# A change to a kernel

A Trainium2 kernel in raw Bass for eight cores. Each change is traced through the code before it is run; then its result is given, and at the end why.

## The inputs

The reference program's inputs, by name, type and shape, before any split over the cores:

~~~text
L0_attn_a_x: float32 [2, 2048, 256]
L0_attn_a_wq: float32 [256, 48]
L0_attn_a_wk: float32 [256, 48]
L0_attn_a_wv: float32 [256, 256]
L0_attn_a_wo: float32 [256, 256]
L0_attn_a_head_dirs: float32 [16, 3]
L0_attn_a_scale: float32 [1]
L0_attn_b_w_qkv: float32 [768, 256]
L0_attn_b_b_qkv: float32 [768]
L0_attn_b_w_out: float32 [256, 256]
L0_attn_b_b_out: float32 [256]
L0_ffn_router_w: float32 [256, 8]
L0_ffn_router_b: float32 [8]
L0_ffn_expert_w: float32 [8, 256, 256]
L0_ffn_expert_b: float32 [8, 256]
~~~

## The kernel

This version passes the check below. Parts that the changes do not touch are left out, as marked.

~~~python
from contextlib import ExitStack
import numpy as np
import concourse.bass as bass
from concourse import mybir
F32 = mybir.dt.float32
BF16 = mybir.dt.bfloat16
ALU = mybir.AluOpType
ACT = mybir.ActivationFunctionType
AX = mybir.AxisListType.X
ds = bass.ds
P = 128
N_CORES = 8
B, T, C, H = 2, 2048, 256, 16
HD = C // H
KC = C // P
NT = T // P
CH = 4
NCH = NT // CH
# ... lines 19 to 23 left out
CHUNK_STEPS = 3
# ... lines 25 to 37 left out
PAIRS = NT // 2
BY_PE = (5, 7, 9, 11, 13, 15)
PSC = 3
# ... lines 41 to 48 left out
def hybrid_kernel(nc, io):
    with ExitStack() as whole:
        def sb(name, shape, dt=F32, ctx=whole):
            return ctx.enter_context(nc.sbuf_tensor(name, shape, dt))
        def ps(name, shape, dt=F32, ctx=whole):
            return ctx.enter_context(nc.psum_tensor(name, shape, dt))
        VO = sb("VO", [P, H, NT, HD])
        STATS = sb("STATS", [P, 2, NT])
        MEAN, RS = STATS[:, 0, :], STATS[:, 1, :]
        identf = sb("identf", [P, P])
        X = sb("X", [P, NT, C])
        own_out = X[:, CH:CH + OWN_TILES, :]
        parts_a = {s: nc.dram_tensor(f"parts_a_{s}", [H, len(A_TERMS), A_D, T], BF16).ap() for s in "qk"}
        parts_b = {s: nc.dram_tensor(f"parts_b_{s}", [H, 3, HD, T], BF16).ap() for s in "qk"}
# ... lines 63 to 65 left out
        def chunk_stats(link, n, scratch):
# ... lines 67 to 70 left out
            link(last)
# ... lines 72 to 74 left out
            link(last)
            nc.vector.tensor_scalar(MEAN[:, ds(n * CH, CH)], meanvar[:, :, 0], 1.0, None, ALU.mult)
            link(nc.vector.tensor_scalar(RS[:, ds(n * CH, CH)], meanvar[:, :, 1], LN_EPS, None, ALU.add))
# ... lines 78 to 80 left out
        def rstd_stage(name):
            with ExitStack() as ctx:
                rooted = ctx.enter_context(nc.semaphore(name + "_rooted"))
                with nc.Block() as block:
# ... lines 85 to 88 left out
                    def _(dve):
                        dve.wait_ge(rooted, 1)
                        nc.vector.reciprocal(RS[:], RS[:])
        def load_stage():
            with ExitStack() as ctx:
# ... lines 94 to 96 left out
                steps = ctx.enter_context(nc.semaphore("ld_steps"))
# ... lines 98 to 223 left out
        def attention_a_stage():
            units1 = [(i, c, min(c + BANK, (i + 1) * P)) for i in range(NT) for c in range(0, (i + 1) * P, BANK)]
            units2 = [(i, max(i * P, c), c + BANK) for i in range(NT) for c in range(0, T, BANK) if c + BANK > i * P]
            n1, n2 = len(units1), len(units2)
            pt_bufs = 4
            with ExitStack() as ctx:
# ... lines 230 to 236 left out
                vst = [sb(f"aa_vst{i}", [P, NT, 32], ctx=ctx) for i in range(2)]
# ... lines 238 to 240 left out
                pmax = sb("aa_pmax", [P, CH, NT], ctx=ctx)
                negmax = sb("aa_negmax", [P, NT], ctx=ctx)
                mrest = sb("aa_mrest", [P, NT], ctx=ctx)
                mparts = sb("aa_mparts", [P, P], BF16, ctx=ctx)
                zeros = sb("aa_zeros", [P, NT], ctx=ctx)
                word = sb("aa_word", [P, 1], ctx=ctx)
                mrow = sb("aa_mrow", [3 * NT, P], BF16, ctx=ctx)
# ... lines 248 to 274 left out
                with nc.Block() as block:
# ... lines 276 to 310 left out
                    def _(dve):
                        link = Linked(dve, clear_steps)
                        for stack in q1 + k1:
                            nc.vector.memset(stack[:].bitcast(mybir.dt.uint32), 0)
                        for v in vst:
                            link(nc.vector.memset(v[:], 0.0))
                            nc.vector.memset(v[:, :, HD], 1.0)
# ... lines 318 to 323 left out
                        def normalise(head):
                            dve.wait_ge(u_turned, head + 1)
                            nc.vector.reciprocal(rsum[:], u_view[:, :, :, HD]).then_inc(summed, 1)
                            dve.wait_ge(summed, head + 1)
                            nc.vector.tensor_tensor(head_out(head), u_view[:, :, :, 0:HD],
                                                    rsum[:].unsqueeze(3).broadcast_to([P, CH, CH, HD]),
# ... lines 330 to 354 left out
                    def _(pool):
# ... lines 356 to 363 left out
                        def copy_values(head, par):
                            src = VO[:, ds(head, 1), :, :].rearrange("p a t d -> p (a t) d")
                            nc.gpsimd.tensor_copy(vst[par][:, :, 0:HD], src).then_inc(v_copied, 1)
                        def split_max(head):
                            pool.wait_ge(max_steps, head * max_links + max_links)
                            pool.wait_ge(m_turned, head)
                            high, mid, low = (mparts[:, i * NT:(i + 1) * NT] for i in range(3))
# ... lines 371 to 379 left out
                        def step(s, par, half):
                            if has_head(s, 1):
                                if not at_first(s):
                                    pool.wait_ge(pv_done, s * NT)
# ... lines 384 to 389 left out
                    def _(act):
                        def copy_acc(head):
                            act.wait_ge(pv_done, head * NT + NT)
                            act.wait_ge(u_turned, head)
                            nc.scalar.activation(u[:], acc[:], ACT.Copy).then_inc(acc_copied, 1)
                        def copy_max_row(head):
                            act.wait_ge(m_turned, head + 1)
                            act.wait_ge(m_in, head * 16)
                            nc.scalar.activation(mrow[:], psM[0:3 * NT, :], ACT.Copy).then_inc(m_row, 1)
                        copy_max_row(0)
                        def step(s, par, half):
                            for n, (i, c0, c1) in enumerate(units2):
# ... lines 402 to 406 left out
                                if not (at_first(s) and i < pt_bufs):
                                    act.wait_ge(pv_done, s * NT + (i + 1 - pt_bufs))
# ... lines 409 to 414 left out
                    def _(pe):
# ... lines 416 to 439 left out
                        def product(head, par, i):
# ... lines 441 to 445 left out
                            for j in range(CH):
                                mm = times_values(acc, j, vst[par][:, i, :], pt[i % pt_bufs][:], i, (i == 0, i == NT - CH + j))
# ... lines 448 to 463 left out
                        def step(s, par, half):
# ... lines 465 to 491 left out
                            for i in range(NT - LAG, NT):
# ... lines 493 to 496 left out
        def out_project_stage(name, w_name, b_name, load_next, n_chunks):
            with ExitStack() as ctx:
# ... lines 499 to 511 left out
                with nc.Block() as block:
# ... lines 513 to 557 left out
                    def _(dve):
# ... lines 559 to 564 left out
                        def back(c):
                            link = Linked(dve, stat_steps, c * (CHUNK_STEPS + (1 if b_name else 0)))
                            x_chunk = X[:, c * CH:(c + 1) * CH, :]
                            if b_name:
                                link(nc.vector.tensor_tensor(x_chunk, x_chunk, bias[:].unsqueeze(1).broadcast_to([P, CH, C]), ALU.add))
# ... lines 570 to 572 left out
                            chunk_stats(link, c, st)
# ... lines 574 to 594 left out
        def ffn_stage(name, weights, n_chunks, stats_after):
            ew, eb, rw, rb, countdown, w_in = weights
            HALF = NE // 2
            with ExitStack() as ctx:
# ... lines 599 to 628 left out
                with nc.Block() as block:
                    @block.scalar
                    def _(act):
# ... lines 632 to 634 left out
                        def chunk(n, par, more):
# ... lines 636 to 639 left out
                            if more:
# ... lines 641 to 645 left out
                    def _(pe):
# ... lines 647 to 663 left out
                        def chunk(n, par, more):
# ... lines 665 to 681 left out
                            for u in range(3, units):
                                if u == 5 and more:
# ... lines 684 to 689 left out
                    def _(dve):
# ... lines 691 to 695 left out
                        def route(n):
                            link = Linked(dve, router_steps, n * router_links)
                            dve.wait_ge(logits_ready, n + 1)
                            link(nc.vector.tensor_tensor(logit[:], psL, over_tokens(rb[:]), ALU.add))
                            link(nc.vector.tensor_reduce(top[:], logit[:], AX, ALU.max))
                            nc.vector.tensor_tensor(logit[:], logit[:], over_experts(top[:]), ALU.subtract).then_inc(shifted, 1)
                            dve.wait_ge(exped, n + 1)
                            link(nc.vector.tensor_reduce(total[:], prob[:], AX, ALU.add))
                            link(nc.vector.reciprocal(total[:], total[:]))
                            link(nc.vector.tensor_tensor(prob[:], prob[:], over_experts(total[:]), ALU.mult))
                            link(nc.vector.tensor_reduce(top[:], prob[:], AX, ALU.max))
                            link(nc.vector.tensor_tensor(hit[:], prob[:], over_experts(top[:]), ALU.is_equal))
                            link(nc.vector.tensor_tensor(hit[:], hit[:], over_tokens(countdown[:]), ALU.mult))
                            link(nc.vector.tensor_reduce(top[:], hit[:], AX, ALU.max))
                            link(nc.vector.tensor_tensor(hit[:], hit[:], over_experts(top[:]), ALU.is_equal))
                            nc.vector.tensor_tensor(gate[:], hit[:], prob[:], ALU.mult).then_inc(gated, 1)
                            dve.wait_ge(gated, n + 1)
                        def chunk(n, more):
                            route(n)
                            link = Linked(dve, x_steps, n * x_links)
                            for u in range(units):
                                t, half = u // 2, u % 2
                                if u == 2:
                                    dve.wait_ge(bias_ready, n + 1)
                                    x_chunk = X[:, ds(n * CH, CH), :]
                                    link(nc.vector.tensor_tensor(x_chunk, psB[:], x_chunk, ALU.add))
                                dve.wait_ge(e_ready, n * units + (u + 1))
                                x_tile = X[:, ds(n * CH + t, 1), :].rearrange("p a n -> p (a n)")
                                for e in range(HALF):
                                    g = half * HALF + e
                                    link(nc.vector.scalar_tensor_tensor(x_tile, psE[u % 2][:, e, :], gate[:, t, g:g + 1],
                                                                        x_tile, ALU.mult, ALU.add))
                                if u == 3 and more:
                                    normalise(n + 1)
                            if stats_after:
                                chunk_stats(link, n, st)
# ... lines 732 to 734 left out
        def project_b_stage():
            with ExitStack() as ctx:
# ... lines 737 to 761 left out
                with nc.Block() as block:
# ... lines 763 to 821 left out
                                        turn_units(back, back % 2)
                                for t in range(CH):
                                    for k in range(KC):
                                        last = nc.tensor.matmul(psV[:, t, :], xnT[:, k, t * P:(t + 1) * P], w[:, k, 2 * C:3 * C],
                                                                start=(k == 0), stop=(k == KC - 1))
                                last.then_inc(v_ready, 1)
                            else:
                                turn_units(back, back % 2)
                        def turn_units(n, par):
                            pe.wait_ge(unit_ready, n + 1)
                            pe.wait_ge(rested, n)
                            for blk in range(HB):
                                for t in range(CH):
                                    last = nc.tensor.transpose(psR[:, blk, t * P:(t + 1) * P], qk[par][:, t, blk * P:(blk + 1) * P], identf[:])
                            last.then_inc(unit_turned, 1)
                        batches(pe, beside)
                    @block.vector
                    def _(dve):
                        dve.wait_ge(w_in, 32)
                        def beside(front, back):
                            if front is not None:
                                n = front
                                dve.wait_ge(turned, n)
                                for t in range(CH):
                                    normalise_tile(xn[:, t, :], n * CH + t).then_inc(normed, 1)
                            if back is not None:
                                m = back
                                unit_vectors(m, qk[back % 2])
                            if front is not None:
                                dve.wait_ge(unit_turned, max(front - 1, 0))
                                for t in range(CH):
                                    dve.wait_ge(qk_ready, n * CH + (t + 1))
                                    nc.vector.tensor_tensor(qk[front % 2][:, t, :], psQK[t % 2][:], bias[:, 0:2 * C], ALU.add).then_inc(qk_taken, 1)
                            if back is not None:
                                dve.wait_ge(high, m + 1)
                                dve.wait_ge(low, m)
                                nc.vector.tensor_tensor(rest[:], psR[:], part[0][:], ALU.subtract).then_inc(rested, 1)
                            if front is not None:
                                dve.wait_ge(v_ready, n + 1)
                                for t in range(CH):
                                    dst = VO[:, :, front * CH + t, :]
                                    nc.vector.tensor_tensor(dst, psV[:, t, :].rearrange("p (h d) -> p h d", h=H),
                                                            bias[:, 2 * C:].rearrange("p (h d) -> p h d", h=H), ALU.add).then_inc(v_taken, 1)
                        def unit_vectors(n, qk):
                            link = Linked(dve, norm_steps, n * 2)
                            dve.wait_ge(squared, n + 1)
                            dve.wait_ge(unit_ready, n)
                            nc.vector.tensor_reduce(norm[:], square[:].rearrange("p t (h d) -> p (t h) d", d=HD), AX, ALU.add).then_inc(summed, 1)
                            dve.wait_ge(rooted, n + 1)
                            link(nc.vector.tensor_scalar(norm[:], norm[:], 1e-12, None, ALU.max))
                            link(nc.vector.reciprocal(norm[:], norm[:]))
                            qk_heads = qk[:].rearrange("p t (h d) -> p (t h) d", d=HD)
                            nc.vector.tensor_tensor(qk_heads, qk_heads, norm[:].unsqueeze(2).broadcast_to([P, CH * 2 * H, HD]),
                                                    ALU.mult).then_inc(unit_ready, 1)
                        batches(dve, beside)
        def attention_b_stage():
            UNIT = 2 * BANK
            per_tile, per_pair = T // UNIT, 2 * T // UNIT
            n_units = NT * per_tile
            q_runs = [(0, 3), (1, 2), (2, 1)]
            k_runs = [3, 2, 1]
            K1 = HD * sum(terms for _, terms in q_runs)
            K2 = K1 + 1
            bank_parts = [(tile, c) for tile in BY_PE for c in range(0, T, BANK)]
            runs = [tiles for p in range(PAIRS) for tiles in [[i for i in (2 * p, 2 * p + 1) if i not in BY_PE]] if tiles]
            run_of = {i: r for r, tiles in enumerate(runs) for i in tiles}
            run_after = {p: [r for r, tiles in enumerate(runs) if tiles[0] // 2 == p] for p in range(PAIRS)}
            n_runs, n_bank_parts = len(runs), len(bank_parts)
            with ExitStack() as ctx:
                def sem(name):
                    return ctx.enter_context(nc.semaphore("ab_" + name))
                f = sb("ab_f", [P, NT, T], ctx=ctx)
                spare = [X[:, NT // 2 + CH * i:NT // 2 + CH * (i + 1), :].rearrange("p t c -> p (t c)").bitcast(BF16) for i in range(2)]
                qs = [sb("ab_qs", [P, T], BF16, ctx=ctx)[:], spare[0]]
                ks = [sb("ab_ks", [P, T], BF16, ctx=ctx)[:], spare[1]]
                neg = sb("ab_neg", [P, NT, T], mybir.dt.uint8, ctx=ctx)
                two = sb("ab_two", [P, P], mybir.dt.uint8, ctx=ctx)
                minus_one = sb("ab_minus_one", [P, P], BF16, ctx=ctx)
                per_right = sb("ab_per_right", [P, P], ctx=ctx)
                vst = sb("ab_vst", [P, NT, 32], ctx=ctx)
# ... lines 902 to 912 stand in the diff
                cleared, stacks_in = sem("cleared"), [sem("stacks_in0"), sem("stacks_in1")]
                c_ready, c_taken = sem("c_ready"), sem("c_taken")
                neg_ready = sem("neg_ready")
                squared, first_squared = sem("squared"), sem("first_squared")
                rooted, arctaned = sem("rooted"), sem("arctaned")
                halved, part_ready = sem("halved"), sem("part_ready")
                logged, part_logged = sem("logged"), sem("part_logged")
# ... lines 920 to 926 stand in the diff
                    return f[:, n // per_tile, n % per_tile * UNIT:(n % per_tile + 1) * UNIT]
                def flat(first, last):
                    return f[:, first:last + 1, :].rearrange("p a t -> p (a t)")
                with nc.Block() as block:
                    @block.sync
                    def _(sp):
                        def load(head):
                            row = 0
                            for part, terms in q_runs:
                                src = parts_b["q"][head:head + 1, part].broadcast_to([terms, HD, T])
                                sp.dma_start(qs[head % 2][row:row + terms * HD, :], src).then_inc(stacks_in[head % 2], 16)
                                row += terms * HD
                            row = 0
                            for terms in k_runs:
                                src = parts_b["k"][head:head + 1, 0:terms].rearrange("a e d t -> (a e d) t")
                                sp.dma_start(ks[head % 2][row:row + terms * HD, :], src).then_inc(stacks_in[head % 2], 16)
                                row += terms * HD
                        sp.wait_ge(cleared, 2)
                        load(0)
                        load(1)
                        for h in range(2, H):
                            sp.wait_ge(c_ready, number(h - 1, "cosines", 0))
                            load(h)
                    @block.tensor
                    def _(pe):
                        def unit(head, kind, n):
                            if number(head, kind, n) >= PSC:
                                before = n - PSC if n >= PSC else max(m for m in range(n_units) if m % PSC == n) - n_units
                                pe.wait_ge(c_taken, number(head, kind, before) + 1)
                            out = psC[n % PSC]
                            i, q0 = n // per_tile, n % per_tile * UNIT
                            rows = K1 if kind == "cosines" else K2
                            for c in range(0, UNIT, BANK):
                                last = nc.tensor.matmul(out[:, c:c + BANK], ks[head % 2][0:rows, i * P:(i + 1) * P],
                                                        qs[head % 2][0:rows, q0 + c:q0 + c + BANK], start=True, stop=kind == "cosines")
                            if kind == "numerators":
                                for c in range(0, UNIT, BANK):
                                    last = nc.tensor.matmul(out[:, c:c + BANK], two8, neg8[:, i, q0 + c:q0 + c + BANK],
                                                            start=False, stop=True)
                            last.then_inc(c_ready, 1)
                        def cosines(head, p, some=range(per_pair)):
                            if p == 0:
                                pe.wait_ge(stacks_in[head % 2], (head // 2 + 1) * n_loads)
                            for m in some:
                                unit(head, "cosines", p * per_pair + m)
                        def numerators(head, p):
                            pe.wait_ge(neg_ready, head * NT + 2 * p + 2)
                            for m in range(per_pair):
                                unit(head, "numerators", p * per_pair + m)
                        def minus_half_angle(head, k):
                            if k >= n_bank_parts:
                                return
                            i, c = bank_parts[k]
                            pe.wait_ge(arctaned, head * PAIRS + i // 2 + 1)
                            pe.wait_ge(part_logged, head * n_bank_parts + k)
                            nc.tensor.matmul(psX[:], per_right[:], f[:, i, c:c + BANK], start=True, stop=False)
                            nc.tensor.matmul(psX[:], minus_one[:], neg8[:, i, c:c + BANK], start=False,
                                             stop=True).then_inc(part_ready, 1)
                        def products(head, p):
                            if p == 0:
                                pe.wait_ge(acc_copied, head)
                            pe.wait_ge(scaled, head * PAIRS + p + 1)
                            for i in (2 * p, 2 * p + 1):
                                for j in range(OWN_TILES):
                                    last = nc.tensor.matmul(sums[32 * j:32 * j + 32, 0, :], vst[:, i, :], f[:, i, j * P:(j + 1) * P],
                                                            start=(i == 0), stop=(i == NT - 1), skip_group_check=True)
                            last.then_inc(pv_done, 1)
                        for p in range(PAIRS):
# ... lines 995 to 1012 stand in the diff
                    @block.vector
                    def _(dve):
                        nc.vector.memset(vst[:], 0.0).then_inc(cleared, 1)
                        dve.wait_ge(cleared, 1)
                        nc.vector.memset(vst[:, :, HD + 1], 1.0)
                        for stack in ks:
                            nc.vector.memset(stack[K1:K1 + 32, :], -1.0)
                        for stack in qs:
                            nc.vector.memset(stack[K1:K1 + 32, :], 1.0)
                        nc.vector.tensor_scalar(minus_one[:], identf[:], -1.0, None, ALU.mult)
                        nc.vector.tensor_scalar(per_right[:], identf[:], 2.0 / float(np.pi), None, ALU.mult)
                        nc.vector.tensor_scalar(two[:], identf[:], TWO8, None, ALU.mult).then_inc(cleared, 1)
                        def clip_cosines(head, p):
                            if head > 0:
                                dve.wait_ge(pv_done, (head - 1) * PAIRS + p + 1)
                            for n in range(p * per_pair, (p + 1) * per_pair):
                                dve.wait_ge(c_ready, number(head, "cosines", n) + 1)
                                nc.vector.tensor_scalar(place_of(n), psC[n % PSC][:], CLIP, -CLIP, ALU.min, ALU.max).then_inc(c_taken, 1)
                        def pair_signs(head, p):
                            dve.wait_ge(c_taken, number(head, "cosines", (p + 1) * per_pair))
                            nc.vector.tensor_scalar(neg[:, 2 * p:2 * p + 2, :], f[:, 2 * p:2 * p + 2, :], 0.0, ONE8,
                                                    ALU.is_lt, ALU.mult).then_inc(neg_ready, 2)
                        def tangents(head, p):
                            dve.wait_ge(rooted, head * PAIRS + p + 1)
                            for n in range(p * per_pair, (p + 1) * per_pair):
                                dve.wait_ge(c_ready, number(head, "numerators", n) + 1)
                                nc.vector.tensor_tensor(place_of(n), psC[n % PSC][:], place_of(n), ALU.mult).then_inc(c_taken, 1)
                        def half_angles(head, run):
                            first, last = runs[run][0], runs[run][-1]
                            dve.wait_ge(arctaned, head * PAIRS + first // 2 + 1)
                            tiles = f[:, first:last + 1, :]
                            nc.vector.scalar_tensor_tensor(tiles, neg[:, first:last + 1, :], float(np.pi) / 2 / ONE8, tiles,
                                                           ALU.mult, ALU.subtract).then_inc(halved, 1)
                        def scale_values(head, p):
# ... lines 1047 to 1054 stand in the diff
                            dve.wait_ge(pv_done, (head + 1) * PAIRS)
                            dve.wait_ge(u_turned, head)
                            nc.vector.tensor_copy(u[:], acc).then_inc(acc_copied, 1)
                        def normalise(head):
                            link = Linked(dve, out_steps, head * out_links)
                            dve.wait_ge(u_turned, head + 1)
                            link(nc.vector.tensor_scalar(least[:], u_view[:, :, HD + 1], 1e-12, None, ALU.mult))
                            link(nc.vector.tensor_tensor(rsum[:], u_view[:, :, HD], least[:], ALU.max))
                            link(nc.vector.reciprocal(rsum[:], rsum[:]))
                            link(nc.vector.tensor_tensor(own_out[:, :, head * HD:(head + 1) * HD], u_view[:, :, 0:HD],
                                                         rsum[:].unsqueeze(2).broadcast_to([P, OWN_TILES, HD]), ALU.mult))
                        for p in range(PAIRS):
                            clip_cosines(0, p)
                            pair_signs(0, p)
                        for h in range(H):
                            more = h + 1 < H
                            for p in range(PAIRS):
                                tangents(h, p)
                                if p == 0 and h > 0:
                                    normalise(h - 1)
                            for run in range(n_runs):
                                half_angles(h, run)
                            for p in range(PAIRS):
                                scale_values(h, p)
                                if more:
                                    if p > 0:
                                        pair_signs(h + 1, p - 1)
                                    clip_cosines(h + 1, p)
                            copy_sums(h)
                            if more:
                                pair_signs(h + 1, PAIRS - 1)
                        normalise(H - 1)
                    @block.gpsimd
                    def _(pool):
                        for h in range(1, H):
                            for p in range(PAIRS):
                                pool.wait_ge(neg_ready, h * NT + 2 * p + 2)
                                nc.gpsimd.tensor_tensor(flat(2 * p, 2 * p + 1), flat(2 * p, 2 * p + 1), flat(2 * p, 2 * p + 1),
                                                        ALU.mult).then_inc(squared, 2)
                    @block.scalar
                    def _(act):
                        def root_pair(head, p):
                            pair = flat(2 * p, 2 * p + 1)
                            if head > 0:
                                act.wait_ge(squared, (head - 1) * NT + 2 * p + 2)
                            else:
                                act.wait_ge(neg_ready, 2 * p + 2)
                                nc.scalar.activation(pair, pair, ACT.Square).then_inc(first_squared, 1)
                                act.wait_ge(first_squared, p + 1)
                            nc.scalar.activation(pair, pair, ACT.Abs_reciprocal_sqrt, bias=1.0, scale=-1.0).then_inc(rooted, 1)
                        def log_run(head, run):
                            tiles = flat(runs[run][0], runs[run][-1])
                            act.wait_ge(halved, head * n_runs + run + 1)
                            nc.scalar.activation(tiles, tiles, ACT.Ln, bias=1.0, scale=2.0).then_inc(logged, 1)
                        def log_part(head, k):
                            if k >= n_bank_parts:
                                return
                            i, c = bank_parts[k]
                            act.wait_ge(part_ready, head * n_bank_parts + k + 1)
                            nc.scalar.activation(f[:, i, c:c + BANK], psX[:], ACT.Ln, bias=1.0,
                                                 scale=-float(np.pi)).then_inc(part_logged, 1)
                        def power(head, i):
                            if i in BY_PE:
                                act.wait_ge(part_logged, head * n_bank_parts + (BY_PE.index(i) + 1) * T // BANK)
                            else:
                                act.wait_ge(logged, head * n_runs + run_of[i] + 1)
                            nc.scalar.activation(f[:, i, :], f[:, i, :], ACT.Exp, scale=POWER,
                                                 accum_out=ncol[:, i:i + 1]).then_inc(f_ready, 1)
                        for h in range(H):
                            for p in range(PAIRS):
                                root_pair(h, p)
                            for p in range(PAIRS):
                                act.wait_ge(c_taken, number(h, "numerators", (p + 1) * per_pair))
                                nc.scalar.activation(flat(2 * p, 2 * p + 1), flat(2 * p, 2 * p + 1), ACT.Arctan).then_inc(arctaned, 1)
                            nc.scalar.preload_act_table_set("natural_log_exp_and_others")
                            for run in run_after[0]:
                                log_run(h, run)
                            log_part(h, 0)
                            for p in range(PAIRS):
                                power(h, 2 * p)
                                log_part(h, 3 * p + 1)
                                if p == PAIRS - 1:
                                    log_part(h, 3 * p + 2)
                                power(h, 2 * p + 1)
                                if p < PAIRS - 1:
# ... lines 1140 to 1143 left out
        def own_first_stage():
            with ExitStack() as ctx:
# ... lines 1146 to 1149 left out
                steps = ctx.enter_context(nc.semaphore("of_steps"))
                with nc.Block() as block:
# ... lines 1152 to 1155 left out
                    def _(dve):
# ... lines 1157 to 1159 left out
                        link = Linked(dve, steps)
                        nc.vector.tensor_copy(kept_stats[:], first_stats)
                        link(nc.vector.tensor_copy(kept[:].rearrange("p t n -> p (t n)"), first))
                        dve.wait_ge(own_in, 16)
                        for c in range(1, NCH):
# ... lines 1165 to 1167 left out
                            link(nc.vector.copy_predicated(first, mine.broadcast_to([P, CW * C // P]), rows))
                            nc.vector.copy_predicated(stats, mine.unsqueeze(2).broadcast_to([P, 2, CH]), kept_stats[:])
                            link(nc.vector.copy_predicated(rows, mine.broadcast_to([P, CW * C // P]), kept[:].rearrange("p t n -> p (t n)")))
# ... lines 1171 to 1222 left out
    for core in range(N_CORES):
# ... lines 1224 to 1241 left out
~~~

## The check

Each version is built for the chip and then run in the instruction-level simulator with its race detector on. The run must end, and the outputs must be finite and agree with the reference within bounds. A version can fail by a data race, a semaphore race, a deadlock, NaN or inf, wrong values, a read of memory that it has not written, or a refusal by the build. The simulator fills memory that was never written with NaN and refuses most reads of bytes that still belong to an earlier tile.

## Change 1, to the kernel above

~~~diff
--- before.py
+++ after.py
@@ -902,11 +902,12 @@
                 u = sb("ab_u", [P, P], ctx=ctx)
                 least = sb("ab_least", [P, OWN_TILES], ctx=ctx)
                 rsum = sb("ab_rsum", [P, OWN_TILES], ctx=ctx)
+                ncol = sb("ab_ncol", [P, NT], ctx=ctx)
                 psC = [ps(f"ab_psC{i}", [P, UNIT], ctx=ctx) for i in range(PSC)]
                 psX = ps("ab_psX", [P, BANK], ctx=ctx)
                 sums = ps("ab_sums", [P, 4, P], ctx=ctx)
                 acc, psT = sums[:, 0, :], sums[:, 1, :]
-                ncol, rcol = sums[:, 2, 0:NT], sums[:, 3, 0:NT]
+                rcol = sums[:, 2, 0:NT]
                 u_view = psT.rearrange("p (j e) -> p j e", j=OWN_TILES)
                 two8 = two[:].bitcast(mybir.dt.float8e4)
                 neg8 = neg[:].bitcast(mybir.dt.float8e4)
@@ -920,7 +921,7 @@
                 f_ready = sem("f_ready")
                 scale_steps, scaled, pv_done = sem("scale_steps"), sem("scaled"), sem("pv_done")
                 acc_copied, u_turned, out_steps = sem("acc_copied"), sem("u_turned"), sem("out_steps")
-                n_loads, out_links, scale_links = 16 * (len(q_runs) + len(k_runs)), 4, 2
+                n_loads, out_links, scale_links = 16 * (len(q_runs) + len(k_runs)), 4, 1
                 def number(head, kind, n):
                     return (2 * head + (kind == "numerators")) * n_units + n
                 def place_of(n):
@@ -995,18 +996,24 @@
                             cosines(0, p)
                         for h in range(H):
                             more = h + 1 < H
+                            def next_cosines(p, some):
+                                if more and p < PAIRS:
+                                    cosines(h + 1, p, some)
                             for p in range(PAIRS):
                                 numerators(h, p)
                             minus_half_angle(h, 0)
+                            minus_half_angle(h, 1)
+                            next_cosines(0, [0])
+                            minus_half_angle(h, 2)
+                            next_cosines(0, [1, 2])
                             for p in range(PAIRS):
-                                minus_half_angle(h, 3 * p + 1)
-                                if more:
-                                    cosines(h + 1, p, range(PSC))
-                                minus_half_angle(h, 3 * p + 2)
+                                minus_half_angle(h, 3 * p + 3)
                                 products(h, p)
-                                minus_half_angle(h, 3 * p + 3)
-                                if more:
-                                    cosines(h + 1, p, range(PSC, per_pair))
+                                minus_half_angle(h, 3 * p + 4)
+                                next_cosines(p, [3])
+                                next_cosines(p + 1, [0])
+                                minus_half_angle(h, 3 * p + 5)
+                                next_cosines(p + 1, [1, 2])
                             pe.wait_ge(acc_copied, h + 1)
                             pe.wait_ge(out_steps, h * out_links)
                             nc.tensor.transpose(psT, u[:], identf[:]).then_inc(u_turned, 1)
@@ -1047,8 +1054,8 @@
                             tiles = slice(2 * p, 2 * p + 2)
                             link = Linked(dve, scale_steps, (head * PAIRS + p) * scale_links)
                             dve.wait_ge(f_ready, head * NT + 2 * p + 2)
+                            nc.vector.reciprocal(vst[:, tiles, HD], ncol[:, tiles])
                             link(nc.vector.reciprocal(rcol[:, tiles], ncol[:, tiles]))
-                            link(nc.vector.tensor_copy(vst[:, tiles, HD], rcol[:, tiles]))
                             nc.vector.tensor_tensor(vst[:, tiles, 0:HD], VO[:, head, tiles, :],
                                                     rcol[:, tiles].unsqueeze(2).broadcast_to([P, 2, HD]), ALU.mult).then_inc(scaled, 1)
                         def copy_sums(head):
~~~

### Trace

1. Hunks in order.
 - Allocation: `ncol` leaves PSUM `sums[:, 2, 0:NT]` for SBUF `ab_ncol` [P, NT]; `rcol` moves from `sums` row 3 to row 2.
 - `scale_links` goes from 2 to 1, which sets the base counts of `scale_steps`.
 - The tensor queue's head loop: the psX parts (`minus_half_angle`) run two indices earlier and units of the next head's cosines move. Touched: psC, psX, `sums`, `c_taken`, `part_logged`, `scaled`.
 - `scale_values`: an unlinked reciprocal writes `vst[:, tiles, HD]`; the copy from rcol goes.

2. Constants. `times_values` and the like aside, T = 2048 and P = 128 give NT = 16 and PAIRS = 8. BANK is not printed; bank-sized matmul outputs and `psX` imply 512 fp32, so UNIT = 1024, per_tile = 2, per_pair = 4, n_units = 32. psC takes 3 × 2 banks, psX one and sums one: 8 banks. bank_parts has 6 × 4 = 24 entries, indices 0 to 23.

3. Is every part issued once and in order? Before the loop come 0, 1, 2. Trip p issues 3p+3, 3p+4, 3p+5: p=0 gives 3, 4, 5; p=3 gives 12, 13, 14; p=6 gives 21, 22, 23. Trip p=7 asks for 24 to 26, which return at `if k >= n_bank_parts`. So `part_ready` counts 24 per head, as `log_part` expects.

4. Are cosine units issued in order? Prologue: units 0, 1, 2. Trip p=0: 3, then 4, then 5, 6. Trip p=3: 15, 16, 17, 18. Trip p=7: 31 only, because `p < PAIRS` stops pair 8. That is 0 to 31 without a gap, so `number(...)+1` names the right count of `c_ready`. With no next head, `more` stops all of them. The `p == 0` call repeats its wait on `stacks_in`, harmlessly.

5. Can psC slots be overwritten early? `unit` keeps its own wait. Unit 0 of head h+1 takes slot 0: largest m with m % 3 == 0 is 30, so `before` = -2 and the wait is for numerator 30 of head h. Unit 1 waits for 31, unit 2 for 29. Unit 4p+4 waits for clip 4p+1, and 4p+6 for clip 4p+3. The slots are guarded.

6. Does the moved work make a cycle? Take trip p with a next head. `minus_half_angle(h, 3p+3)` waits for `part_logged` 3p+3, meaning `log_part(3p+2)`. The scalar lines 1140 to 1143 that place parts 3p+2 and 3p+3 for p < 7 are left out; what is printed has 3p+1 between the two powers, and the count requires those two after `power(h, 2p+1)` and before the next trip.
 - Part 3p+2 was issued in trip p-1, behind only unit 4p. Unit 4p needs clip 4p-3, whose gate is `pv_done` of pair p-1, given by products earlier in that trip.
 - Units 4p+1 and 4p+2 need clips 4p-2 and 4p-1; unit 4p-1 was issued already. So the tensor queue reaches part 3p+3.
 - `products(h, p)` needs `scaled`, hence `f_ready` of 2p and 2p+1. The vector queue before it needs only clips of pair p-1, all four supplied.
 - Part 3p+4 needs part 3p+3 logged, already issued ahead of the products. Unit 4p+3 then needs clip 4p, whose `pv_done` comes from products just issued.
 No wait points forward.

7. Do powers get their parts? Tile 5 needs 4 logged, and trip 2 has logged through 7. Tile 11 needs 16 and trip 5 has logged index 16. Tile 13 needs 20; index 19 precedes it. Tile 15 needs 24: indices 22 and 23 are logged at p=7, both issued in tensor trip 6. Part 23 waits for `log_part(22)`, after `power(14)`, which wants no later tensor work.
 First trips: part 1 waits for `log_part(0)`, part 2 for `log_part(1)` after `power(0)`. The latter hangs on `halved`, which needs only arctans. These complete.

8. Is the source of an early part ready and still intact? It waits for `arctaned` of its own pair. Its neg8 and f slices are first overwritten for head h+1 by `pair_signs` and `clip_cosines` of that pair, after `pv_done`; all four parts of tile 2p+1 precede that pair's products, since power needs them. Closed.

9. Bank conflicts in `sums`. The Trainium skill's PSUM page says two engines on one bank and quadrant at once raise a collision, even at different columns. Products write row 0 of this bank; rcol lies in it too. Parts 3p+3 now precede `products(h, p)`, so a scalar write of ncol into the bank by `power(2p+2)` could have met them; but ncol is in SBUF now and the scalar queue no longer touches `sums`.
 The vector write of rcol for pair p+1: with a next head, the vector queue has passed `clip_cosines(h+1, p)` and its `pv_done` wait. In the last head that clip is absent. Does anything else order it? `f_ready` of tile 2p+3 follows `log_part(3p+4)`, which waits for part 3p+4, issued after `products(h, p)`. The TensorE page states matmuls complete in program order, so the products are done. For p=6 this is part 22, which exists. Ordered for every pair.
 For pair 0, transposes into psT are behind `normalise(h-1)`, which waits for `u_turned`; products of pair 0 wait for `scaled`. `copy_sums` waits for all products.

10. The new reciprocal. It reads `ncol[:, tiles]`, SBUF [P, 2], after `f_ready` h·16+2p+2, and writes [P, 2] of vst: legal. Every column is written by `accum_out` before its read. It carries no increment; does `scaled` cover it? The linked reciprocal behind it is waited for before the product issues, and the queue is strict FIFO. Its bytes are read by no vector instruction, so the stale same-engine read that the VectorE page warns of does not arise. The tensor engine reads them after `scaled`. Earlier readers, products of head h-1, finished before `copy_sums`.
 Next head's `power` rewriting ncol follows the numerators' `c_taken`, from vector instructions after all of head h's reads.

11. Link count: one linked instruction per call, base (head·8+p)·1: 0, 1, ..., 127. It agrees with `scale_links = 1`. rcol is read only after its link.

12. Space, in bytes per partition: f 131072, neg 32768, VO 16384, X 16384, qs and ks 8192, vst 2048, identf, per_right and u 1536, minus_one 256, two 128, STATS 128, least and rsum 32, ncol 64. The sum is 208992 of about 212992. The growth is 64 bytes; allocations in left-out lines are not visible, and about 4000 bytes remain for them.

13. Weighing: no fault was found. The riskiest access is the rcol write beside products in the last head, closed by `act.wait_ge(part_ready, head * n_bank_parts + k + 1)` through part 3p+4. Left-out scalar lines hold the remaining doubt, for a deadlock. The forecast is that the version passes.

Verdict before the run: it passes the check (chance of passing: 92 in 100).

### Result

The version passed the check. It also gave the right result on a Trainium2 chip.

## Why change 1 passed

A near version failed with a data race:

~~~text
PsumBankConflict: PSUM bank conflict (core 0): Activation WRITE(ab_sums) and the earlier DVE WRITE(ab_sums) both use PSUM bank 7, partitions 0-31, and nothing orders them: the earlier instruction is DVE instruction #1316 and engine Activation is only synchronized with DVE instructions through #1309.
Prior Instruction I-17749 : DVE Reciprocal wait:S[ab_f_ready]>=2 out=[dt.float32@ab_sums_set+384:[[512, 128], [1, 2]]] in=[dt.float32@ab_sums_set+256:[[512, 128], [1, 2]]]  update:S[ab_scale_steps]++1
[cut]
~~~

From that version to this one:

~~~diff
--- before.py
+++ after.py
@@ -903,9 +903,10 @@
                 least = sb("ab_least", [P, OWN_TILES], ctx=ctx)
                 rsum = sb("ab_rsum", [P, OWN_TILES], ctx=ctx)
+                ncol = sb("ab_ncol", [P, NT], ctx=ctx)
                 psC = [ps(f"ab_psC{i}", [P, UNIT], ctx=ctx) for i in range(PSC)]
                 psX = ps("ab_psX", [P, BANK], ctx=ctx)
                 sums = ps("ab_sums", [P, 4, P], ctx=ctx)
                 acc, psT = sums[:, 0, :], sums[:, 1, :]
-                ncol, rcol = sums[:, 2, 0:NT], sums[:, 3, 0:NT]
+                rcol = sums[:, 2, 0:NT]
                 u_view = psT.rearrange("p (j e) -> p j e", j=OWN_TILES)
                 two8 = two[:].bitcast(mybir.dt.float8e4)
@@ -921,5 +922,5 @@
                 scale_steps, scaled, pv_done = sem("scale_steps"), sem("scaled"), sem("pv_done")
                 acc_copied, u_turned, out_steps = sem("acc_copied"), sem("u_turned"), sem("out_steps")
-                n_loads, out_links, scale_links = 16 * (len(q_runs) + len(k_runs)), 4, 2
+                n_loads, out_links, scale_links = 16 * (len(q_runs) + len(k_runs)), 4, 1
                 def number(head, kind, n):
                     return (2 * head + (kind == "numerators")) * n_units + n
@@ -1054,6 +1055,6 @@
                             link = Linked(dve, scale_steps, (head * PAIRS + p) * scale_links)
                             dve.wait_ge(f_ready, head * NT + 2 * p + 2)
+                            nc.vector.reciprocal(vst[:, tiles, HD], ncol[:, tiles])
                             link(nc.vector.reciprocal(rcol[:, tiles], ncol[:, tiles]))
-                            link(nc.vector.tensor_copy(vst[:, tiles, HD], rcol[:, tiles]))
                             nc.vector.tensor_tensor(vst[:, tiles, 0:HD], VO[:, head, tiles, :],
                                                     rcol[:, tiles].unsqueeze(2).broadcast_to([P, 2, HD]), ALU.mult).then_inc(scaled, 1)
~~~

The cause is the placement of `ncol`. The diff moves `minus_half_angle(h, 3 * p + 3)` ahead of `products(h, p)`, which waits for `scaled`. Earlier that part came after the products. The scalar queue's wait on it, through `part_ready`, then likely held `power(h, 2 * p + 2)` until the vector engine had finished with pair p; the scalar lines for that point are left out. With the order gone, the exp's `accum_out` may run while `scale_values` works.

The near version has the new order but keeps `ncol, rcol = sums[:, 2, 0:NT], sums[:, 3, 0:NT]`. Its message names DVE Reciprocal, waiting `S[ab_f_ready]>=2`: pair 0 of head 0, reading offset 256 and writing offset 384. The Activation instruction is not named. The only Activation write into `ab_sums` in the printed lines is `accum_out=ncol[:, i:i + 1]`, so it is likely tile 2's.

The rule comes from the PSUM page and the message: two engines may not be in one bank and quadrant unordered, even at different columns. Here `ncol = sb("ab_ncol", [P, NT], ctx=ctx)` takes the scalar engine out of bank 7. The remaining `rcol` write, for pair p+1, is ordered after `products(h, p)` through part 3p+4.

The trace in hindsight. The forecast was right. Step 9 decided it: "the scalar queue no longer touches `sums`", plus the chain through part 3p+4 for the `rcol` write in the last head. One clause is false: step 6 says part 3p+2 was issued in trip p-1 "behind only unit 4p". For p above 0 that trip also issues `products(h, p - 1)`, part 3p+1 and unit 4p-1 ahead of it, and for p = 0 part 2 is issued before the loop, behind unit 0. Unit 4p-1 needs clip 4p-4, which has the same `pv_done` gate as clip 4p-3, so the conclusion of step 6 stands. The recount agrees: parts 0 to 23, units 0 to 31, bases 0 to 127, and 208992 bytes. Step 9 named the products as the scalar write's possible partner; the near run met the vector reciprocal instead, which the same move to SBUF removes. Steps 6 and 7 rested on inferred places for `log_part` in the left-out scalar lines. The pass settles the deadlock doubt and the space doubt of step 12.

To carry over. When work on one queue is moved ahead of an instruction that waits on a second engine, check whether a third engine's PSUM writes were ordered only through that place. Compare them by bank and quadrant, not by column.
